# A change to a kernel

A Trainium2 kernel in raw Bass. Each change is traced through the code before it is run; then its result is given, and at the end why.

## The inputs

From the reference program:

~~~python
kernel_name = 'mk_hybrid_d1_jaxref_r8_df8f7e'
~~~

The reference program's inputs, by name, type and shape:

~~~text
L0_attn_a_hidden_state: float32 [4, 512, 128]
L0_attn_a_Wq: float32 [128, 32]
L0_attn_a_bq: float32 [32]
L0_attn_a_Wk: float32 [128, 32]
L0_attn_a_bk: float32 [32]
L0_attn_a_Wv: float32 [128, 32]
L0_attn_a_bv: float32 [32]
L0_attn_a_Wg: float32 [128, 32]
L0_attn_a_bg: float32 [32]
L0_attn_a_Wo: float32 [32, 128]
L0_attn_a_bo: float32 [128]
L0_attn_b_in_proj_w: float32 [128, 512]
L0_attn_b_conv_w: float32 [256, 4]
L0_attn_b_conv_b: float32 [256]
L0_attn_b_x_proj_w: float32 [256, 40]
L0_attn_b_dt_proj_w: float32 [8, 256]
L0_attn_b_dt_proj_b: float32 [256]
L0_attn_b_A_log: float32 [256, 16]
L0_attn_b_D_skip: float32 [256]
L0_attn_b_out_proj_w: float32 [256, 128]
L0_ffn_Wqkv: float32 [6, 128, 3072]
L0_ffn_q_scale: float32 [6, 64]
L0_ffn_k_scale: float32 [6, 64]
L0_ffn_Wo: float32 [6, 1024, 128]
L0_ffn_ln_g: float32 [6, 128]
L0_ffn_ln_b: float32 [6, 128]
L0_ffn_W1: float32 [6, 128, 682]
L0_ffn_b1: float32 [6, 682]
L0_ffn_W2: float32 [6, 341, 128]
L0_ffn_b2: float32 [6, 128]
~~~

## The kernel

This version passes the check below. Parts that the changes do not touch are left out, as marked.

~~~python
import numpy as np
import concourse.bass as bass
from concourse import mybir
from contextlib import ExitStack
F32 = mybir.dt.float32
F32R = mybir.dt.float32r
BF16 = mybir.dt.bfloat16
I32 = mybir.dt.int32
ALU = mybir.AluOpType
ACT = mybir.ActivationFunctionType
AX = mybir.AxisListType
P = 128
B, T, D = 4, 512, 128
EPS = 1e-5
DEPTH, HEADS, DH, WIN = 6, 16, 64, 32
# ... lines 16 to 20 left out
TILES = T // P
# ... lines 22 to 27 left out
PHASE = DEPTH * B
# ... lines 29 to 31 left out
MASKED = -1e30
# ... lines 33 to 36 left out
NST, DIN, RANK, CONV = 16, 256, 8, 4
BC = 2 * NST
SHIFT = 2 * (CONV - 1)
# ... lines 40 to 44 left out
def cnt(it, per_unit, j, k=0):
    return it * (TILES * per_unit) + (per_unit * j + k)
# ... lines 47 to 50 left out
def build(nc, a):
    ctx = ExitStack()
    with ctx:
# ... lines 54 to 76 left out
        psum = ctx.enter_context(nc.psum_tensor("psum", [P, 8, CH], F32))
        proj_ps = [psum[:, 0, :], psum[:, 1, :]]
        tr_ps = [psum[:, 2, :], psum[:, 3, :]]
        s_ps = [psum[:, 4, :], psum[:, 5, :]]
        o_ps = [psum[:, 6, :], psum[:, 7, :]]
# ... lines 82 to 97 left out
        live["w2"] = sb("w2", [P, 3, D])
# ... lines 99 to 153 left out
        gla_kv = [s_ps[1], o_ps[0], o_ps[1], tr_ps[0]]
        fctx.close()
        def mamba_buffers():
            mb = {}
            mb["win"] = fsb("mb_in_w", [P, 2 * DIN])
            mb["taps"] = fsb("mb_taps", [P, CONV, DIN])
# ... lines 160 to 195 left out
        S = {n: sem(n) for n in (
            "xs_hi", "xs_lo", "wstaged", "whi_done", "wconv", "qkv_mm", "sq_done", "m_done", "red_done",
            "seed", "newton", "add_done", "rot_done", "v_ev", "vp0", "vp1", "vp2", "vp3", "pn_done", "oT_ev", "qkT_mm",
            "qkT_ev", "s_mm", "max_done", "sub_done", "den_sum", "exp1_done", "exp0_done", "den_done", "pT_mm", "pT_ev",
            "o_mm", "wo_in", "w1_in", "w2_in", "vec_in", "qks_in", "rots_done", "d1_mm", "d1_ev",
            "d2_mm", "xc_ev", "d3_mm", "logv_done", "rstd_done", "xn1", "xn2", "d4_mm",
            "gelu_done", "h_done", "hidden_done", "d5_mm", "stream")}
        N = {n: sem("norm_" + n) for n in (
            "center_mm", "sq", "centered", "var_mm", "var", "log", "seed", "newton", "diag", "spread_mm")}
        ln_done = [sem("ln0_done"), S["stream"], sem("ln2_done"), sem("ln3_done")]
        vp_sem = [S["vp0"], S["vp1"], S["vp2"], S["vp3"]]
        def pe_proj(it, u, c, layer):
# ... lines 208 to 218 left out
            nc.tensor.matmul(proj_ps[c % 2], xh, wh, start=True, stop=False)
            nc.tensor.matmul(proj_ps[c % 2], xh, wl, start=False, stop=False)
            nc.tensor.matmul(proj_ps[c % 2], xl, wh, start=False, stop=True).then_inc(S["qkv_mm"], 1)
        def pe_qk_t(it, u, after, groups):
            for g in groups:
# ... lines 224 to 226 left out
                elif after:
# ... lines 228 to 233 left out
        def pe_probs_t(it, u, qk_after):
            for g in range(2):
                nc.tensor.wait_ge(S["pn_done"], cnt(it, 2, u, 2))
                if qk_after:
                    nc.tensor.wait_ge(S["qkT_ev"], cnt(it, 4, u + 1, g + 3))
                else:
                    wait(nc.tensor, S["pT_ev"], cnt(it, 2, u - 1, g + 1))
                for i in range(4):
                    hp = 4 * g + i
                    last = nc.tensor.transpose(tr_ps[g][:, i * P:(i + 1) * P],
                                               m["p"][:, hp, :, :].rearrange("p a k -> p (a k)"),
                                               ident[:, :])
                last.then_inc(S["pT_mm"], 1)
        def pe_scores(it, u, half):
            t = u % TILES
            if half == 0:
                nc.tensor.wait_ge(S["qkT_ev"], cnt(it, 4, u, 4))
                for g in range(2):
                    wait(nc.tensor, S["exp1_done" if g else "sub_done"], cnt(it, 1, u))
                    nc.tensor.matmul(s_ps[g], onehot[64 * g:64 * g + 64, 1 if t == 0 else 0, :],
                                     maskrow[64 * g:64 * g + 64, :], start=True, stop=False,
                                     skip_group_check=True)
            for hp in range(4 * half, 4 * half + 4):
                for par in range(2):
                    rows = slice(64 * par, 64 * par + 64)
                    for w in range(WPT):
                        last = nc.tensor.matmul(
                            s_ps[par][WIN * w:WIN * w + WIN, 64 * hp:64 * hp + 64],
                            m["qt"][rows, hp, WIN * w:WIN * w + WIN],
                            m["kt"][rows, hp, t * P + WIN * w:t * P + WIN * w + 2 * WIN],
                            start=False, stop=True, skip_group_check=True)
                    if hp == HP - 1:
                        last.then_inc(S["s_mm"], 1)
        def pe_pv(it, u, half):
            for hp in range(4 * half, 4 * half + 4, 2):
                for w in range(WPT):
                    for j in range(2):
                        for par in range(2):
                            rows = slice(64 * par, 64 * par + 64)
                            last = nc.tensor.matmul(
                                o_ps[par][64 * j:64 * j + 64, P * (hp // 2) + WIN * w:P * (hp // 2) + WIN * w + WIN],
                                m["vp"][rows, u % TILES, w, DH * (hp + j):DH * (hp + j) + DH],
                                m["pt"][rows, hp + j, WIN * w:WIN * w + WIN],
# ... lines 277 to 285 stand in the diff
        def pe_pv_banks(e, u):
            if u == 0:
                nc.tensor.wait_ge(S["xc_ev"], 2 * (e + 1))
                nc.tensor.wait_ge(S["logv_done"], e + 1)
            elif u == 1:
                nc.tensor.wait_ge(S["h_done"], 2 * e + 1)
            elif u == 2:
                nc.tensor.wait_ge(S["hidden_done"], e + 1)
            else:
                nc.tensor.wait_ge(S["stream"], B + e + 1)
        def pe_wo(it, u, out=o_ps[0]):
            t = u % TILES
            if t == 0:
                nc.tensor.wait_ge(S["wo_in"], ((it + u // TILES) // B + 1) * 16)
            nc.tensor.wait_ge(S["oT_ev"], cnt(it, 2, u, 2))
            for hp in range(HP):
                last = nc.tensor.matmul(out[:, 0:P], m["wo"][:, hp, :], m["ot"][:, hp, :],
                                        start=(hp == 0), stop=(hp == HP - 1))
            last.then_inc(S["d1_mm"], 1)
        def pe_center(e, out=o_ps[0]):
            nc.tensor.wait_ge(S["d1_ev"], cnt(e, 1, TILES))
            nc.tensor.matmul(out, center[:, :], xf[:, e % B, 0:T], start=True, stop=True).then_inc(S["d2_mm"], 1)
        def pe_var(e, out=o_ps[1]):
            nc.tensor.wait_ge(S["xc_ev"], 2 * (e + 1))
            nc.tensor.matmul(out, mean[:, :], ln_sq[:, :], start=True, stop=True).then_inc(S["d3_mm"], 1)
        def pe_up(e, j, added_):
            if j == 0:
                nc.tensor.wait_ge(S["w1_in"], (e // B + 1) * 16)
                nc.tensor.wait_ge(S["xn2"], e + 1)
            if j > 0:
                nc.tensor.wait_ge(S["h_done"], 2 * e + j)
                nc.tensor.wait_ge(S["gelu_done"], 3 * e + j)
            if j < 2:
                nc.tensor.wait_ge(S["d1_ev"], added_)
            at, n = DT_TILES[j]
# ... lines 321 to 332 stand in the diff
            if j == 0:
                nc.tensor.wait_ge(S["xn2"], e + 1)
                nc.tensor.wait_ge(S["logv_done"], e + 1)
            if j == 2:
                nc.tensor.wait_ge(S["h_done"], 2 * e + 1)
                nc.tensor.wait_ge(S["gelu_done"], 3 * e + 1)
            at, n = DT_TILES[j]
            nc.tensor.matmul(tail_ps[j][1][:n, :], m["w1"][:, DI + at:DI + at + n], m["xn"][:, :], start=True, stop=True)
            nc.tensor.matmul(tail_ps[j][0][:n, :], m["w1"][:, at:at + n], m["xn"][:, :],
                             start=True, stop=True).then_inc(S["d4_mm"], 1)
        def pe_tail_down(e):
            nc.tensor.wait_ge(S["hidden_done"], e + 1)
            for j, (_, n) in enumerate(DT_TILES):
                last = nc.tensor.matmul(tail_ps[1][0], m["w2"][:n, j, :], m["h"][:n, j, :], start=(j == 0), stop=(j == 2))
            last.then_inc(S["d5_mm"], 1)
        def pe_norm_center(b, out):
            nc.tensor.wait_ge(x_ready, 2 * B + b + 1)
            wait(nc.tensor, ln_done[2], b)
            nc.tensor.matmul(out, center[:, :], xm[:, b, :], start=True, stop=True).then_inc(N["center_mm"], 1)
        def pe_norm_var(b, out):
            nc.tensor.wait_ge(N["sq"], b + 1)
            for t in range(TILES):
                last = nc.tensor.matmul(out[:, t:t + 1], norm_sq[:, t * P:(t + 1) * P], mean[:, 0:1], start=True, stop=True)
            last.then_inc(N["var_mm"], 1)
        def pe_norm_spread(b, out):
            nc.tensor.wait_ge(N["diag"], b + 1)
            nc.tensor.matmul(out, mean[:, :], norm_sq[:, :], start=True, stop=True).then_inc(N["spread_mm"], 1)
        def pe_body(layer, j, mlp, ahead, norm=False):
            it = layer * B + j
            for u in range(TILES):
                two, three = layer + (j + (u + 2) // TILES) // B, layer + (j + (u + 3) // TILES) // B
                added_ = cnt(it, 1, u)
# ... lines 365 to 375 stand in the diff
                if proj:
                    pe_proj(it, u + 2, 3, two)
                if mlp and u == 0:
# ... lines 379 to 389 stand in the diff
                    pe_norm_center(0, proj_ps[0])
                if proj:
                    pe_proj(it, u + 2, 4, two)
                if mlp and u == 0:
                    pe_var(it - 1)
                if mlp and u == 2:
                    pe_up(it - 1, 2, added_)
                if nxt:
                    pe_scores(it, u + 1, 1)
                if norm and u == 2:
# ... lines 400 to 406 stand in the diff
                pe_pv(it, u, 1)
                if ahead or u + 3 < TILES:
                    pe_proj(it, u + 3, 1, three)
        def pe_ffn(first):
            last, layer = first + PHASE - 1, first // B
            for u in range(2):
                for c in range(NCH):
                    pe_proj(first, u, c, layer)
            pe_qk_t(first, 0, False, range(4))
            pe_scores(first, 0, 0)
            pe_scores(first, 0, 1)
            pe_proj(first, 2, 0, layer)
            pe_proj(first, 2, 1, layer)
            for j in range(B):
                pe_body(layer, j, j > 0, True)
            for l in range(layer + 1, layer + DEPTH - 1):
                for j in range(B):
                    pe_body(l, j, True, True)
# ... lines 425 to 428 left out
            pe_wo(last, 3)
# ... lines 430 to 434 left out
            pe_down(last, cnt(last, 1, TILES))
        def act_square(it, u, c):
            nc.scalar.wait_ge(S["qkv_mm"], cnt(it, NCH, u, c + 1))
            wait(nc.scalar, S["red_done"], cnt(it, QKC, u, c - 1))
            nc.scalar.activation(m["sq"][:, c % 2, :], proj_ps[c % 2], ACT.Square).then_inc(S["sq_done"], 1)
        def act_v(it, u, c):
# ... lines 441 to 444 left out
            nc.scalar.activation(
                m["v"][:, u % 2, :, 256 * c:256 * c + 256].rearrange("p a (i e) -> p i a e", e=DH),
                proj_ps[c % 2].rearrange("p (i a e) -> p i a e", a=2, e=DH), ACT.Copy).then_inc(S["v_ev"], 1)
        def act_out_t(it, u):
            nc.scalar.wait_ge(S["o_mm"], cnt(it, 2, u, 2))
            wait(nc.scalar, S["d1_mm"], cnt(it, 1, u))
            for g in range(2):
                nc.scalar.activation(m["ot"][:, 4 * g:4 * g + 4, :], o_ps[g].rearrange("p (i q) -> p i q", i=4), ACT.Copy)\
                    .then_inc(S["oT_ev"], 1)
# ... lines 454 to 469 left out
        def act_exp_odd(it, u):
# ... lines 471 to 473 left out
            for hp in range(HP):
                last = nc.scalar.activation(m["p"][:, hp, 1, :], s_ps[1][:, 2 * WIN * hp:2 * WIN * (hp + 1)], ACT.Exp,
                                            bias=m["mx"][:, 1, hp:hp + 1],
                                            accum_out=m["den"][:, 1, hp:hp + 1])
            last.then_inc(S["exp1_done"], 1)
        def act_exp_even(it, u):
            nc.scalar.wait_ge(S["sub_done"], cnt(it, 1, u, 1))
            nc.scalar.activation(m["p"][:, :, 0, :], m["p"][:, :, 0, :], ACT.Exp)\
                .then_inc(S["exp0_done"], 1)
        def act_center(e, src=o_ps[0]):
            nc.scalar.wait_ge(S["d2_mm"], e + 1)
            wait(nc.scalar, S["xn1"], e)
            nc.scalar.activation(ln_xc[:, :], src, ACT.Copy).then_inc(S["xc_ev"], 1)
            wait(nc.scalar, S["d5_mm"], e)
            nc.scalar.activation(ln_sq[:, :], src, ACT.Square).then_inc(S["xc_ev"], 1)
        def act_norm_square(b, src):
            nc.scalar.wait_ge(N["center_mm"], b + 1)
            wait(nc.scalar, N["spread_mm"], b)
            nc.scalar.activation(norm_sq[:, :], src, ACT.Square).then_inc(N["sq"], 1)
            nc.scalar.activation(xf[:, b, 1:1 + T], src, ACT.Copy).then_inc(N["centered"], 1)
# ... lines 494 to 500 left out
        def act_rstd(e, src=o_ps[1]):
# ... lines 502 to 506 left out
        def act_gelu(e, j, src=o_ps[1]):
# ... lines 508 to 517 left out
        def act_xs(it, u):
            t, b = u % TILES, (it + u // TILES) % B
            wait(nc.scalar, S["qkv_mm"], cnt(it, NCH, u - 1))
            nc.scalar.wait_ge(S["stream"], it + u // TILES + 1)
# ... lines 522 to 525 left out
            nc.scalar.activation(m["wh"][:, (k // 4) % 2, bass.ds((k % 4) * WQ, WQ)], m["wst"][:, 0, :], ACT.Copy)\
                .then_inc(S["whi_done"], 1)
        def act_body(layer, j, mlp, ahead, more, norm=False):
            it = layer * B + j
            for u in range(TILES):
                proj, nxt = ahead or u + 2 < TILES, ahead or u + 1 < TILES
                if ahead or u + 3 < TILES:
                    act_xs(it, u + 3)
                if nxt:
                    act_qk_t(it, u + 1, (0, 1))
                if proj:
                    act_square(it, u + 2, 2)
                if nxt:
                    act_qk_t(it, u + 1, (2, 3))
                if proj:
                    act_square(it, u + 2, 3)
                if mlp and u == 0:
                    act_center(it - 1)
# ... lines 544 to 551 stand in the diff
                    act_rstd(it - 1)
                if u == 0 and more:
                    act_weights(it)
                if mlp and u == 2:
                    act_gelu(it - 1, 2)
                if mlp and u in (1, 2):
                    nc.scalar.preload_act_table_set("natural_log_exp_and_others")
                if proj:
                    act_v(it, u + 2, 1)
                if ahead or u + 3 < TILES:
                    act_square(it, u + 3, 0)
                if norm and u == 2:
                    act_norm_square(0, proj_ps[0])
                if nxt:
                    act_exp_odd(it, u + 1)
                    act_exp_even(it, u + 1)
                if norm and u == 2:
                    act_norm_seed(0, proj_ps[1])
# ... lines 570 to 572 left out
        def act_ffn(first):
            last = first + PHASE - 1
# ... lines 575 to 599 left out
            act_center(last)
# ... lines 601 to 611 left out
        def dve_rotate(layer, j, u, chunks):
# ... lines 613 to 615 left out
            for c in chunks:
                o = 2 * DH * (c // 2)
                ps = proj_ps[c % 2].rearrange("p (h e) -> p h e", e=DH).unsqueeze(1).to_broadcast([P, 2, HC, DH])
# ... lines 619 to 644 left out
        def dve_softmax_in(it, u):
            V.wait_ge(S["s_mm"], cnt(it, 2, u, 2))
            wait(V, S["exp1_done"], cnt(it, 1, u))
# ... lines 648 to 652 left out
            V.tensor_tensor(m["p"][:, :, 0, :], s_ps[0].rearrange("p (h k) -> p h k", k=2 * WIN),
                            m["mx"][:, 0, :].unsqueeze(2).to_broadcast([P, HP, 2 * WIN]), ALU.add)\
                .then_inc(S["sub_done"], 1)
        def dve_den(it, u):
# ... lines 657 to 660 left out
            V.wait_ge(S["exp1_done"], cnt(it, 1, u, 1))
            wait(V, S["pn_done"], cnt(it, 2, u - 1))
            V.reciprocal(m["rden"][:, u % 2, :, :], m["den"][:, :, :]).then_inc(S["den_done"], 1)
        def stream(b):
            return ((slice(0, 64), xf[0:64, b, 0:T]), (slice(64, 128), xf[64:128, b, 1:1 + T]))
        def dve_wo(it, u, src=o_ps[0]):
            b, at = (it + u // TILES) % B, u % TILES * P
            V.wait_ge(S["d1_mm"], cnt(it, 1, u, 1))
            low, high = xf[0:64, b, at:at + P], xf[64:128, b, 1 + at:1 + at + P]
            V.tensor_tensor(low, src[0:64, 0:P], low, ALU.add)
            V.tensor_tensor(high, src[64:128, 0:P], high, ALU.add).then_inc(S["d1_ev"], 1)
        def dve_norm(e):
            V.wait_ge(S["vec_in"], (e // B + 1) * 16)
            V.wait_ge(S["rstd_done"], e + 1)
            wait(V, S["d4_mm"], 3 * e)
            V.scalar_tensor_tensor(m["xn"][:, :], ln_xc[:, :], m["vec"][:, 0:1], ln_rstd[:, :], ALU.mult, ALU.mult)\
                .then_inc(S["xn1"], 1)
            V.wait_ge(S["xn1"], e + 1)
            V.tensor_scalar(m["xn"][:, :], m["xn"][:, :], m["vec"][:, 1:2], None, ALU.add).then_inc(S["xn2"], 1)
        def dve_hidden(e, j, src=o_ps[0]):
# ... lines 681 to 685 left out
        def dve_down(e, src=o_ps[0]):
            V.wait_ge(S["d5_mm"], e + 1)
            V.wait_ge(S["d1_ev"], cnt(e, 1, TILES))
            for rows, x in stream(e % B):
                last_ = V.scalar_tensor_tensor(x, src[rows, :], m["vec"][rows, 8:9], x, ALU.add, ALU.add)
            last_.then_inc(S["stream"], 1)
        def dve_sum(b):
            V.wait_ge(S["stream"], PHASE + b + 1)
            for rows, x in stream(b):
                last = V.tensor_tensor(xm[rows, b, :], xm[rows, b, :], x, ALU.add)
            last.then_inc(x_ready, 1)
        def dve_norm_scale(b, rs):
            V.wait_ge(N["spread_mm"], b + 1)
            V.wait_ge(N["centered"], b + 1)
            V.memset(xpad[0:64, b, SHIFT - 1:SHIFT], 0.0).then_inc(ms["zero"], 1)
            V.tensor_tensor(xf[:, b, 1:1 + T], xf[:, b, 1:1 + T], rs, ALU.mult).then_inc(ln_done[2], 1)
        def dve_body(layer, j, mlp, ahead, norm=False):
            it = layer * B + j
            for u in range(TILES):
                proj, nxt, prev = ahead or u + 2 < TILES, ahead or u + 1 < TILES, mlp or u > 0
                if proj:
                    dve_rotate(layer, j, u + 2, (0,))
# ... lines 708 to 718 stand in the diff
                if mlp and u == 1:
# ... lines 720 to 726 stand in the diff
                if mlp and u == 2:
                    dve_hidden(it - 1, 2)
                if nxt:
                    dve_softmax_in(it, u + 1)
                if norm and u >= 2:
                    dve_sum(u - 1)
                if mlp and u == 0:
                    dve_norm(it - 1)
                if u == 0 and ahead and j == B - 1:
                    dve_tables(layer + 1, 0)
                if u == 2 and ahead and j == B - 1:
                    dve_tables(layer + 1, 1)
        def dve_weights(it):
            k = it + B
            par, at = (k // 4) % 2, (k % 4) * WQ
            V.wait_ge(S["wstaged"], (k + 1) * 16)
            hi = m["wh"][:, par, bass.ds(at, WQ)]
            V.tensor_scalar(hi, m["wst"][:, 0, :], 1.0, None, ALU.mult).then_inc(S["whi_done"], 1)
# ... lines 745 to 747 left out
        def dve_ffn(first):
            last, layer = first + PHASE - 1, first // B
# ... lines 750 to 765 left out
            dve_wo(last, 3)
            dve_norm(last)
            for j in range(3):
                dve_hidden(last, j)
            dve_down(last)
# ... lines 771 to 800 left out
        def pool_rotate(it, u, norm, xs):
            qk = m["qk"][:, u % 2, :]
            wait(G, S["qkT_mm"], cnt(it, 4, u - 1))
            for c in range(QKC):
# ... lines 805 to 810 left out
                if norm and c == 0:
# ... lines 812 to 822 left out
            G.wait_ge(N["var"], b + 1)
            G.wait_ge(N["seed"], b + 1)
            G.tensor_tensor(t_, y, y, ALU.mult).then_inc(N["newton"], 1)
            G.wait_ge(N["newton"], 4 * b + 1)
            G.tensor_tensor(t_, t_, var, ALU.mult).then_inc(N["newton"], 1)
            G.wait_ge(N["newton"], 4 * b + 2)
            G.tensor_scalar(t_, t_, -0.5 * P, 1.5 * P, ALU.mult, ALU.add).then_inc(N["newton"], 1)
            G.wait_ge(N["newton"], 4 * b + 3)
            G.tensor_tensor(y, y, t_, ALU.mult).then_inc(N["newton"], 1)
            G.wait_ge(N["newton"], 4 * b + 4)
            G.tensor_tensor(norm_sq[:, :].rearrange("p (t q) -> p t q", t=TILES),
                            ident[:, :].unsqueeze(1).to_broadcast([P, TILES, P]),
                            y.unsqueeze(2).to_broadcast([P, TILES, P]), ALU.mult).then_inc(N["diag"], 1)
        def pool_body(layer, j, ahead, more, norm=False):
            it = layer * B + j
            for u in range(TILES):
                if ahead or u + 2 < TILES:
                    pool_rotate(it, u + 2, True, ahead or u + 3 < TILES)
# ... lines 841 to 846 stand in the diff
        def pool_ffn(first):
            layer = first // B
            G.wait_ge(zeroed, 3)
            pool_xs(first, 0)
            pool_xs(first, 1)
            pool_rotate(first, 0, False, False)
            pool_xs(first, 2)
            pool_rotate(first, 1, False, False)
            for j in range(B):
                pool_body(layer, j, True, True)
            for l in range(layer + 1, layer + DEPTH - 1):
                for j in range(B):
                    pool_body(l, j, True, True)
            for j in range(B):
                pool_body(layer + DEPTH - 1, j, j < B - 1, j < B - 1 or first == 0, first == 0 and j == B - 1)
        SP = nc.sync
        def sp_pairs(it, u):
            t = u % TILES
# ... lines 865 to 891 left out
        def sp_w2(layer):
            l = layer % DEPTH
            wait(SP, S["d5_mm"], layer * B)
            SP.dma_start(m["w2"][:, 0:2, :], a["W2"][l, 0:2 * P, :].rearrange("(j p) n -> p j n", p=P))\
                .then_inc(S["w2_in"], 16)
            SP.dma_start(m["w2"][0:DI - 2 * P, 2, :], a["W2"][l, 2 * P:DI, :]).then_inc(S["w2_in"], 16)
            SP.wait_ge(S["stream"], B + layer * B)
# ... lines 899 to 946 left out
        def act_ln(stage):
            n = LN_ORDER[stage] * B
            for b in range(B):
                nc.scalar.wait_ge(lnc_mm, n + b + 1)
                if stage % 2:
                    for rows, x in stream(b):
# ... lines 953 to 963 left out
        def dve_ln(stage):
            n = LN_ORDER[stage] * B
            def scale(b):
                V.wait_ge(ln_spread, n + b + 1)
                if stage % 2:
                    for rows, x in stream(b):
# ... lines 970 to 986 left out
        def dve_add(stage):
            V.wait_ge(S["stream"], B + PHASE * stage)
            for b in range(B):
                for rows, x in stream(b):
# ... lines 991 to 996 left out
        def pe_gla():
            nc.tensor.wait_ge(gs["in"], 16 * len(GLA_IN))
            nc.tensor.wait_ge(ln_done[0], B)
            banks = [proj_ps[0], proj_ps[1], tr_ps[0], tr_ps[1]]
# ... lines 1001 to 1007 left out
            nc.tensor.matmul(s_ps[0], gb["zero"][:, :], gb["v"][:, :], start=True, stop=False)
            def gather(v, r):
                nc.tensor.wait_ge(gs["sq"], v + 1)
                nc.tensor.wait_ge(gs["gather_sel"], v + 1)
                nc.tensor.matmul(s_ps[0], gb["gather"][:, r, :], gb["sq"][:, r, :], start=False, stop=False)\
                    .then_inc(gs["sum_mm"], 1)
            def spread(v, r, first=False):
# ... lines 1015 to 1017 left out
                nc.tensor.matmul(proj_ps[r % 2], gb["spread"][:, r, :, :].rearrange("p b k -> p (b k)"), gb["v"][:, :],
# ... lines 1019 to 1029 left out
            nc.tensor.matmul(s_ps[0], gb["zero"][:, :], gb["v"][:, :], start=False, stop=True).then_inc(gs["sum_mm"], 1)
# ... lines 1031 to 1036 left out
        def act_gla():
            nc.scalar.wait_ge(gs["in"], 16 * len(GLA_IN))
            banks = [proj_ps[0], proj_ps[1], tr_ps[0], tr_ps[1]]
# ... lines 1040 to 1060 left out
            nc.scalar.activation(gb["o"][:, :], s_ps[0], ACT.Copy).then_inc(gs["o_ev"], 1)
        def dve_gla():
            V.memset(gb["zero"][:, :], 0.0).then_inc(gs["zero"], 1)
            V.wait_ge(gs["proj_ev"], 4)
            def one(v, r, first=False):
# ... lines 1066 to 1068 left out
                V.tensor_tensor(gla_kv[r], proj_ps[r % 2], gb["k"][:, :], ALU.mult).then_inc(gs["kv"], 1)
# ... lines 1070 to 1103 left out
        def sp_mamba(sp):
            sp.wait_ge(S["qkT_mm"], cnt(PHASE, 4, 0))
            sp.wait_ge(S["rot_done"], cnt(PHASE, QKC, 0))
            sp.dma_start(mb["taps"][:], a["mb_taps"].to_broadcast([P, CONV, DIN])).then_inc(ms["in"], 16)
# ... lines 1108 to 1111 left out
        T_ = nc.tensor
        def mb_conv(b, j, taps):
            if 0 in taps:
                T_.wait_ge(ms["zero"], b + 1)
                T_.wait_ge(ln_done[2], b + 1)
            if 0 in taps and b > 0:
                T_.wait_ge(ms["delta"], 2 * b)
                if j == 1 and b > 1:
                    T_.wait_ge(x_ready, 3 * B + b - 1)
            for k in taps:
                last = T_.matmul(front[j], mb["wt"][:, k, P * j:P * j + P], xpad[:, b, k:k + T],
                                 start=(k == 0), stop=(k == CONV - 1))
            if CONV - 1 in taps:
                last.then_inc(ms["conv_mm"], 1)
        def mb_gate(b, j):
            T_.wait_ge(ms["u_ev"], 2 * b + j + 1)
            T_.matmul(front[j], mb["win"][:, DIN + P * j:DIN + P * j + P], xf[:, b, 1:1 + T], start=True, stop=True)\
                .then_inc(ms["z_mm"], 1)
        def mb_x_proj(b):
            T_.wait_ge(ms["u_ev"], 2 * b + 2)
            T_.wait_ge(ms["z_ev"], 2 * b + 1)
            for j in range(2):
                last = T_.matmul(front[0], mb["xw"][:, j, :], mb["u"][:, j, :], start=(j == 0), stop=(j == 1))
            last.then_inc(ms["xd_mm"], 1)
        def mb_dt_proj(b, j):
            T_.wait_ge(ms["low"], b + 1)
            if j == 0:
                T_.wait_ge(ms["z_ev"], 2 * b + 2)
            else:
                T_.wait_ge(ms["rest"], b + 1)
            T_.matmul(dt_ps[j], mb["dtw"][:, P * j:P * j + P], mb["xdt"][:, :], start=True, stop=True)\
                .then_inc(ms["dt_mm"], 1)
        def mb_spread(s):
            b, n = divmod(s, NST)
            if n == 0:
                T_.wait_ge(ms["lo"], b + 1)
            if s >= 2:
                T_.wait_ge(ms["h"], 2 * s - 2)
            T_.matmul(mb_b[s % 2], mb["bc"][:, n, :], mb["parts"][:, b % 2, :], start=True, stop=True)\
                .then_inc(ms["b_mm"], 1)
            wait(T_, ms["c_ev"], s)
            T_.matmul(mb_c, mb["bc"][:, NST + n, :], mb["parts"][:, b % 2, :], start=True, stop=True)\
                .then_inc(ms["c_mm"], 1)
        def mb_skip(b):
            wait(T_, ms["yo"], 2 * b)
            for j in range(2):
                last = T_.matmul(mb_y[j], mb["skip"][:, j, :], mb["u"][:, j, :], start=True, stop=False)
            last.then_inc(ms["skip_mm"], 1)
        def mb_state_sum(s, j):
            T_.wait_ge(ms["hc"], 2 * s + j + 1)
            T_.matmul(mb_y[j], ident[:, :], mb["hc"][:, s % 2, j, :], start=False, stop=(s % NST == NST - 1))\
                .then_inc(ms["y_mm"], 1)
        def mb_out(b):
            T_.wait_ge(ms["yo"], 2 * b + 2)
            T_.wait_ge(ms["delta"], 2 * min(b + 2, B))
            for j in range(2):
                last = T_.matmul(out_ps, mb["wout"][:, j, :], mb["yo"][:, j, :], start=(j == 0), stop=(j == 1))
# ... lines 1169 to 1196 stand in the diff
            for s in range(STEPS_M):
                b, n = divmod(s, NST)
                if n == 1:
                    mb_skip(b)
                if s > 0:
                    mb_state_sum(s - 1, 0)
                if s + 1 < STEPS_M:
                    mb_spread(s + 1)
                if s > 0:
                    mb_state_sum(s - 1, 1)
                if n == 1 and b > 0:
                    mb_out(b - 1)
                if b + 1 < B:
                    if n == 0 and b == 0:
                        T_.wait_ge(ms["delta"], 2)
                        pe_norm_center(3, front[0])
                    if n == 1 and b == 0:
                        pe_norm_var(3, front[1])
                    if n == 2 and b == 0:
                        pe_norm_spread(3, front[1])
                    if n == (2 if b == 0 else 0):
                        if b == 0:
                            T_.wait_ge(N["centered"], B)
                        mb_conv(b + 1, 0, (0, 1))
                    if n == (3 if b == 0 else 2):
                        mb_conv(b + 1, 0, (2, 3))
                    if n == (4 if b == 0 else 3):
                        if b == 0:
                            T_.wait_ge(ln_done[2], B)
                        mb_conv(b + 1, 1, (0, 1))
                    if n == (5 if b == 0 else 4):
                        mb_conv(b + 1, 1, (2, 3))
# ... lines 1229 to 1270 left out
        def mb_relu_back(b, j):
            A_.wait_ge(ms["relu"], 2 * b + j + 1)
            A_.wait_ge(ms["poly"], 2 * QUADS * b + 2 * (QUADS - 1) + j + 1)
            A_.activation(dt_ps[j], mb["rl"][:, j, :], ACT.Copy).then_inc(ms["quad"], 1)
        def mb_decay(s):
            b, n = divmod(s, NST)
            for j in range(2):
                if n == 0:
                    A_.wait_ge(ms["delta"], 2 * b + j + 1)
                if s >= 2:
                    A_.wait_ge(ms["h"], 2 * s + j - 3)
                A_.activation(mb["da"][:, s % 2, j, :], mb["dl"][:, b % 2, j, :], ACT.Exp,
                              scale=mb["a"][:, j, n:n + 1]).then_inc(ms["da"], 1)
            if n == 7 and b + 1 < B:
                mb_silu(b + 1)
                A_.preload_act_table_set("natural_log_exp_and_others")
            A_.wait_ge(ms["c_mm"], s + 1)
            wait(A_, ms["hc"], 2 * (s - 1))
# ... lines 1289 to 1297 stand in the diff
            mb_silu(0)
            act_gelu(e, 0, tail_ps[0][1])
            act_gelu(e, 1, tail_ps[1][1])
            mb_first_part(0)
            act_gelu(e, 2, tail_ps[2][1])
            A_.wait_ge(ms["cols"], 2 + QUADS)
            mb_middle_part(0)
            for j in range(2):
                mb_dt_exp(0, j)
            for i in range(QUADS):
# ... lines 1308 to 1313 stand in the diff
            for s in range(STEPS_M):
                b, n = divmod(s, NST)
                mb_decay(s)
                if s == 1:
                    act_norm_square(3, front[0])
                if s == 2:
                    act_norm_seed(3, front[1])
                if b + 1 < B:
                    if n == 7:
                        mb_first_part(b + 1)
                    if n == 8:
                        mb_middle_part(b + 1)
                    if n == 9:
                        mb_dt_exp(b + 1, 0)
                    if n == 10:
                        mb_dt_exp(b + 1, 1)
                        mb_quad(b + 1, 0, 0)
                        mb_quad(b + 1, 0, 1)
                    if n in (11, 12, 13):
                        mb_quad(b + 1, n - 10, 0)
                        mb_quad(b + 1, n - 10, 1)
                    if n == 14:
                        mb_relu_back(b + 1, 0)
                        mb_relu_back(b + 1, 1)
        def dve_mamba():
            e = PHASE - 1
# ... lines 1340 to 1347 stand in the diff
            V.tensor_scalar(mb["a"][:, :, :], mb["a"][:, :, :], -1.0, None, ALU.mult).then_inc(ms["cols"], 1)
            def rest_part(b):
                V.wait_ge(ms["hi"], b + 1)
                V.tensor_tensor(mb["rest"][64:P, :], front[0][64:P, :], mb["parts"][64:P, b % 2, :], ALU.subtract)\
                    .then_inc(ms["rest"], 1)
            def last_part(b):
                V.wait_ge(ms["mid"], b + 1)
                V.tensor_tensor(mb["parts"][96:P, b % 2, :], mb["rest"][96:P, :], mb["parts"][96:P, b % 2, :], ALU.subtract)\
                    .then_inc(ms["lo"], 1)
            def poly(b, i, j):
                V.wait_ge(ms["quad"], 2 * (QUADS + 1) * b + 2 * i + j + 1)
                if i > 0:
                    V.wait_ge(ms["poly"], 2 * QUADS * b + 2 * (i - 1) + j + 1)
                V.scalar_tensor_tensor(mb["pl"][:, j, :], dt_ps[j], LOG1P_QUADS[i][1], mb["pl" if i else "e"][:, j, :],
                                       ALU.add, ALU.mult).then_inc(ms["poly"], 1)
            def delta(b, j):
                V.wait_ge(ms["quad"], 2 * (QUADS + 1) * b + 2 * QUADS + j + 1)
                V.wait_ge(ms["poly"], 2 * QUADS * b + 2 * (QUADS - 1) + j + 1)
# ... lines 1366 to 1380 left out
                    V.wait_ge(ms["da"], 2 * s + j + 1)
                    wait(V, ms["hc"], 2 * s + j - 3)
                    V.tensor_tensor_scan(mb["h"][:, s % 2, j, :], mb["da"][:, s % 2, j, :], bu_ps[s % 2][j], 0.0,
                                         ALU.mult, ALU.add).then_inc(ms["h"], 1)
            def gated(b):
                V.wait_ge(ms["z_ev"], 2 * b + 2)
                wait(V, ms["out_mm"], b)
                for j in range(2):
                    V.wait_ge(ms["y_mm"], 2 * NST * b + 2 * (NST - 1) + j + 1)
                    V.tensor_tensor(mb["yo"][:, j, :], mb_y[j], mb["zs"][:, b % 2, j, :], ALU.mult).then_inc(ms["yo"], 1)
            def residual(b):
                V.wait_ge(ms["out_mm"], b + 1)
                V.tensor_tensor(xm[:, b, :], xm[:, b, :], out_ps, ALU.add).then_inc(x_ready, 1)
            dve_hidden(e, 0, tail_ps[0][0])
            dve_hidden(e, 1, tail_ps[1][0])
            rest_part(0)
            dve_hidden(e, 2, tail_ps[2][0])
            last_part(0)
# ... lines 1399 to 1405 stand in the diff
            for j in range(2):
                delta(0, j)
            for s in range(STEPS_M):
                b, n = divmod(s, NST)
                inputs(s)
                if b + 1 < B and n == 8:
                    rest_part(b + 1)
                if b + 1 < B and n == 9:
                    last_part(b + 1)
                scan(s)
                if s == 2:
                    dve_norm_scale(3, front[1])
                if b > 0 and n == 0:
                    gated(b - 1)
                if b > 0 and n == 2:
                    residual(b - 1)
                if b + 1 < B and n in (10, 11, 12, 13):
                    poly(b + 1, n - 10, 0)
                    poly(b + 1, n - 10, 1)
                if b + 1 < B and n == 14:
                    delta(b + 1, 0)
# ... lines 1427 to 1441 stand in the diff
                G.tensor_tensor(mb["du"][:, b % 2, j, :], mb["dl"][:, b % 2, j, :], mb["u"][:, j, :], ALU.mult)\
                    .then_inc(ms["du"], 1)
            pool_norm(1)
            pool_norm(2)
            du(0, 0)
            du(0, 1)
            for s in range(STEPS_M):
                b, n = divmod(s, NST)
                G.wait_ge(ms["c_ev"], s + 1)
                for j in range(2):
                    G.wait_ge(ms["h"], 2 * s + j + 1)
                    wait(G, ms["y_mm"], 2 * s + j - 3)
                    G.tensor_tensor(mb["hc"][:, s % 2, j, :], mb["h"][:, s % 2, j, :], mb["c"][:, s % 2, :], ALU.mult)\
                        .then_inc(ms["hc"], 1)
                if s == 1:
                    pool_norm(3)
                if b + 1 < B and n == NST - 2:
                    du(b + 1, 0)
                    du(b + 1, 1)
# ... lines 1461 to 1465 left out
        def _(sp):
# ... lines 1467 to 1476 left out
            sp_ffn(PHASE)
# ... lines 1478 to 1481 left out
        def _(pe):
# ... lines 1483 to 1496 left out
            pe_ffn(PHASE)
# ... lines 1498 to 1505 left out
        def _(act):
# ... lines 1507 to 1514 left out
            act_ffn(PHASE)
# ... lines 1516 to 1525 left out
        def _(dve):
# ... lines 1527 to 1544 left out
            dve_ffn(PHASE)
            dve_add(2)
        @block.gpsimd
        def _(pool):
            pool_gla()
            pool_ffn(0)
            pool_mamba()
            pool_ffn(PHASE)
def constants():
# ... lines 1554 to 1569 left out
    prev = np.where(tau[:, None] > tau[None, :], MASKED, 0.0)
    own = np.where(tau[:, None] < tau[None, :], MASKED, 0.0)
    maskrow = np.zeros((64, HC, 2 * WIN), np.float32)
    maskrow[:WIN] = np.concatenate([prev, own], 1)[:, None, :]
# ... lines 1574 to 1639 left out
~~~

## The check

Each version is built for the chip and then run in the instruction-level simulator with its race detector on. The run must end, and the outputs must be finite and agree with the reference within bounds. A version can fail by a data race, a semaphore race, a deadlock, NaN or inf, wrong values, a read of memory that it has not written, or a refusal by the build. The simulator fills memory that was never written with NaN and refuses most reads of bytes that still belong to an earlier tile. The race detector takes semaphore waits and drains, with what follows from them, as order. Queue order serves between TensorE's matmuls and transposes, except in the row-tile case below; on another engine it does not order a compute instruction's write after an earlier compute instruction's read, whatever the distance. It also counts as data races, when nothing orders them, two engines on one PSUM bank and 32-partition quadrant, reads included; two matmuls from different row tiles of one tiling mode into one bank and quadrant; and two Pool instructions in which different Q7 cores both read or both write the same 16 partitions, the cores being counted from each operand's start partition. A wait on an engine's compute instruction covers its earlier compute instructions. Most reads of SBUF or PSUM bytes last written under another tensor's name are refused, padding included.

## Change 1, to the kernel above

~~~diff
--- before.py
+++ after.py
@@ -277,9 +277,11 @@
                                 start=True, stop=True)
                             if half == 1 and hp == 6 and w == WPT - 1 and j == 1:
                                 last.then_inc(S["o_mm"], 1)
-        def pe_pv_ready(it, u, mlp):
+        def pe_pv_ready(it, u, mlp, alone):
             nc.tensor.wait_ge(vp_sem[u % TILES], it * PAIRS + PAIRS * (u // TILES + 1))
             nc.tensor.wait_ge(S["pT_ev"], cnt(it, 2, u, 2))
+            if alone:
+                return
             wait(nc.tensor, S["d1_ev"], cnt(it, 1, u))
             if mlp:
                 pe_pv_banks(it - 1, u)
@@ -321,12 +323,12 @@
             nc.tensor.matmul(o_ps[1][:n, :], m["w1"][:, DI + at:DI + at + n], m["xn"][:, :], start=True, stop=True)
             nc.tensor.matmul(o_ps[0][:n, :], m["w1"][:, at:at + n], m["xn"][:, :],
                              start=True, stop=True).then_inc(S["d4_mm"], 1)
-        def pe_down(e, added_):
+        def pe_down(e, added_, out=o_ps[0]):
             nc.tensor.wait_ge(S["d1_ev"], added_)
             nc.tensor.wait_ge(S["w2_in"], (e // B + 1) * 32)
             nc.tensor.wait_ge(S["hidden_done"], e + 1)
             for j, (_, n) in enumerate(DT_TILES):
-                last = nc.tensor.matmul(o_ps[0], m["w2"][:n, j, :], m["h"][:n, j, :], start=(j == 0), stop=(j == 2))
+                last = nc.tensor.matmul(out, m["w2"][:n, j, :], m["h"][:n, j, :], start=(j == 0), stop=(j == 2))
             last.then_inc(S["d5_mm"], 1)
         tail_ps = ((s_ps[0], s_ps[1]), (tr_ps[0], tr_ps[1]), (s_ps[0], s_ps[1]))
         def pe_tail_up(e, j):
@@ -365,11 +367,14 @@
                 proj, nxt, prev = ahead or u + 2 < TILES, ahead or u + 1 < TILES, mlp or u > 0
                 if nxt:
                     pe_qk_t(it, u + 1, prev, (0, 1))
-                if norm and u == 3:
-                    pe_norm_spread(0, proj_ps[1])
                 if proj:
                     pe_proj(it, u + 2, 2, two)
-                if prev:
+                if norm and u == 3:
+                    nc.tensor.wait_ge(S["exp1_done"], cnt(it, 1, u, 1))
+                    pe_down(it - 1, added_ - 1, s_ps[1])
+                    nc.tensor.wait_ge(S["sub_done"], cnt(it, 1, u, 1))
+                    pe_wo(it, u - 1, s_ps[0])
+                elif prev:
                     pe_wo(it, u - 1)
                 if nxt:
                     pe_qk_t(it, u + 1, prev, (2, 3))
@@ -379,11 +384,11 @@
                     pe_center(it - 1)
                 if mlp and u in (1, 2):
                     pe_up(it - 1, u - 1, added_)
-                if mlp and u == 3:
+                if mlp and u == 3 and not norm:
                     pe_down(it - 1, added_)
+                pe_probs_t(it, u, nxt)
                 if norm and u == 3:
-                    pe_norm_center(1, proj_ps[0])
-                pe_probs_t(it, u, nxt)
+                    pe_norm_spread(0, proj_ps[1])
                 if nxt:
                     pe_scores(it, u + 1, 0)
                 if norm and u == 2:
@@ -400,7 +405,7 @@
                     pe_norm_var(0, proj_ps[1])
                 if proj:
                     pe_proj(it, u + 2, 5, two)
-                pe_pv_ready(it, u, mlp)
+                pe_pv_ready(it, u, mlp, norm and u == 3)
                 if ahead or u + 3 < TILES:
                     pe_proj(it, u + 3, 0, three)
                 pe_pv(it, u, 0)
@@ -544,8 +549,6 @@
                 if mlp and u in (1, 2):
                     act_gelu(it - 1, u - 1)
                 act_probs_t(it, u)
-                if norm and u == 3:
-                    act_norm_square(1, proj_ps[0])
                 if proj:
                     act_v(it, u + 2, 0)
                 if mlp and u == 0:
@@ -708,11 +711,13 @@
                 dve_den(it, u)
                 if norm and u == 2:
                     dve_sum(0)
-                if norm and u == 3:
-                    dve_norm_scale(0, proj_ps[1])
                 if proj:
                     dve_rotate(layer, j, u + 2, (1,))
-                if prev:
+                if norm and u == 3:
+                    dve_down(it - 1, s_ps[1])
+                    dve_wo(it, u - 1, s_ps[0])
+                    dve_norm_scale(0, proj_ps[1])
+                elif prev:
                     dve_wo(it, u - 1)
                 if proj:
                     dve_rotate(layer, j, u + 2, (2, 3))
@@ -720,7 +725,7 @@
                     dve_hidden(it - 1, 0)
                 if mlp and u == 2:
                     dve_hidden(it - 1, 1)
-                if mlp and u == 3:
+                if mlp and u == 3 and not norm:
                     dve_down(it - 1)
                 if proj:
                     dve_rnorm(it, u + 2)
@@ -841,6 +846,8 @@
                 else:
                     pool_probs(it, u)
                 if norm and u == 2:
+                    pool_mamba_weights()
+                if norm and u == 3:
                     pool_norm(0)
                 if u == 0 and more:
                     pool_weights(it)
@@ -1169,28 +1176,32 @@
             last.then_inc(ms["out_mm"], 1)
         def pe_mamba():
             e = PHASE - 1
-            pe_norm_var(1, proj_ps[1])
-            pe_wo(e, 3, s_ps[0])
-            pe_norm_spread(1, proj_ps[1])
+            pe_norm_center(1, proj_ps[0])
             mamba_in(T_)
             T_.wait_ge(ms["weights"], 3)
-            T_.wait_ge(S["oT_ev"], cnt(PHASE, 2, 0))
+            T_.wait_ge(S["oT_ev"], cnt(PHASE, 2, 0) - 1)
             mb_conv(0, 0, (0, 1))
+            T_.wait_ge(S["d1_ev"], cnt(PHASE, 1, 0) - 1)
+            pe_wo(e, 3, s_ps[0])
+            mb_conv(0, 0, (2, 3))
             pe_center(e, s_ps[0])
-            pe_norm_center(2, proj_ps[0])
-            mb_conv(0, 0, (2, 3))
+            pe_norm_var(1, proj_ps[1])
+            mb_conv(0, 1, (0, 1))
+            T_.wait_ge(S["stream"], PHASE + B - 1)
             pe_var(e, s_ps[1])
-            mb_conv(0, 1, range(CONV))
-            pe_norm_var(2, proj_ps[1])
+            mb_conv(0, 1, (2, 3))
+            pe_norm_spread(1, proj_ps[1])
             pe_tail_up(e, 0)
             mb_gate(0, 0)
             mb_gate(0, 1)
             pe_tail_up(e, 1)
             mb_x_proj(0)
             pe_tail_up(e, 2)
+            pe_norm_center(2, proj_ps[0])
             mb_dt_proj(0, 0)
             mb_dt_proj(0, 1)
             pe_tail_down(e)
+            pe_norm_var(2, proj_ps[1])
             pe_norm_spread(2, proj_ps[1])
             T_.wait_ge(ln_done[2], 3)
             mb_spread(0)
@@ -1289,9 +1300,9 @@
             A_.activation(mb["c"][:, s % 2, :], mb_c, ACT.Copy).then_inc(ms["c_ev"], 1)
         def act_mamba():
             e = PHASE - 1
+            act_norm_square(1, proj_ps[0])
+            act_center(e, s_ps[0])
             act_norm_seed(1, proj_ps[1])
-            act_center(e, s_ps[0])
-            act_norm_square(2, proj_ps[0])
             act_rstd(e, s_ps[1])
             mamba_in(A_)
             A_.activation(mb["a"][:, :, :], mb["alog"][:, :, :], ACT.Exp).then_inc(ms["a1"], 1)
@@ -1308,6 +1319,8 @@
                 for j in range(2):
                     mb_quad(0, i, j)
                 if i == 0:
+                    act_norm_square(2, proj_ps[0])
+                if i == 1:
                     act_norm_seed(2, proj_ps[1])
             for j in range(2):
                 mb_relu_back(0, j)
@@ -1340,8 +1353,8 @@
             for i, (mid, _) in enumerate(LOG1P_QUADS):
                 V.memset(mb["quad"][:, i:i + 1], mid).then_inc(ms["cols"], 1)
             dve_wo(e, 3, s_ps[0])
+            dve_norm(e)
             dve_norm_scale(1, proj_ps[1])
-            dve_norm(e)
             mamba_in(V)
             V.tensor_scalar(mb["b2"][:, :], mb["cols"][:, :, 1], 2.0, None, ALU.mult).then_inc(ms["cols"], 1)
             V.wait_ge(ms["a1"], 1)
@@ -1399,7 +1412,7 @@
             dve_down(e, tail_ps[1][0])
             dve_sum(3)
             for i in range(QUADS):
-                if i == 2:
+                if i == 3:
                     dve_norm_scale(2, proj_ps[1])
                 for j in range(2):
                     poly(0, i, j)
@@ -1427,15 +1440,15 @@
                     delta(b + 1, 1)
             gated(B - 1)
             residual(B - 1)
-        def pool_mamba():
+        def pool_mamba_weights():
             mamba_in(G)
-            e = PHASE - 1
             G.tensor_tensor(mb["wt"][:, :, :], mb["taps"][:, :, :],
                             mb["win"][:, 0:DIN].unsqueeze(1).to_broadcast([P, CONV, DIN]), ALU.mult)\
                 .then_inc(ms["weights"], 1)
             for j in range(2):
                 G.tensor_tensor(mb["skip"][:, j, :], ident[:, :], mb["cols"][:, j, 2:3].to_broadcast([P, P]), ALU.mult)\
                     .then_inc(ms["weights"], 1)
+        def pool_mamba():
             def du(b, j):
                 G.wait_ge(ms["delta"], 2 * b + j + 1)
                 wait(G, ms["bu"], 2 * NST * (b - 1))
~~~

### Trace

1. The hunks in order.
 - `pe_pv_ready` gains `alone`, which skips the `d1_ev` wait and `pe_pv_banks` (o_ps banks 6, 7).
 - `pe_down` gains `out`.
 - `pe_body`, norm and u == 3: `pe_down` goes to s_ps[1] (bank 5) and `pe_wo(it, 2)` to s_ps[0] (bank 4), after waits on `exp1_done` and `sub_done`. `pe_norm_spread(0)` moves after `pe_probs_t`, and `pe_norm_center(1)` leaves.
 - `act_body` loses `act_norm_square(1)`.
 - `dve_body` at u == 3 runs `dve_down`, `dve_wo`, `dve_norm_scale(0)` in that order.
 - `pool_body` runs `pool_mamba_weights` at u == 2 and `pool_norm(0)` at u == 3.
 - `pe_mamba`, `act_mamba`, `dve_mamba` and `pool_mamba` are reordered.

2. Values. The norm body is the last one of the first phase: PHASE = 24, it = 23, e = 23, TILES = 4. At u = 3, `added_` = cnt(23,1,3) = 95. Here `ahead` is false, so `proj` and `nxt` are false at u = 3, and `proj` is false at u = 2.

3. Can `pe_down(22, 94, s_ps[1])` start before the data exist? It waits `d1_ev` >= 94, `w2_in`, and `hidden_done` >= 23. The third hidden chunk comes from `dve_hidden(22, 2)` at u = 2. Count of `d1_ev`: unit k of 23 gives 92 + k + 1. In body u, `dve_wo(it, u-1)` adds unit u-1, so after body u = 2 the value is 94. The wait is reachable.

4. Bank 5 readers: `act_exp_odd(23, 3)` reads s_ps[1] and increments `exp1_done` to cnt(23,1,3,1) = 96; the new wait is `exp1_done` >= cnt(it,1,u,1) = 96. The max over s_ps[1] in the left-out lines of `dve_softmax_in` precedes the bias that exp uses, so it is covered through that bias. Bank 4: `sub_done` >= 96, given by the `tensor_tensor` that reads s_ps[0]. Both banks are drained before the new writes.

5. Does an engine deadlock arise? ACT at u = 2 issues `act_exp_odd(23,3)`, then `act_norm_seed(0, proj_ps[1])`, which needs `var_mm`; PE issued `pe_norm_var(0)` at u = 2. DVE at u = 3 runs `dve_den`, then `dve_down(22, s_ps[1])`: `d5_mm` >= 23 from `pe_down`; `d1_ev` >= cnt(22,1,4) = 92, already true. Next `dve_wo(23, 2, s_ps[0])` waits `d1_mm` >= 95, from `pe_wo(23, 2)`. `pe_wo` waits `oT_ev` >= cnt(23,2,2,2) = 190, produced by `act_out_t(23,2)` from `o_mm`. In act_body the `act_out_t` placement is in left-out lines; PE had `pe_wo` at this same position before, so its supply is unaltered.

6. Then `dve_norm_scale(0)` waits `spread_mm` >= 1 and `centered` >= 1. PE issues `pe_norm_spread(0)` after `pe_probs_t(23, 3, False)`. That needs `pn_done` >= cnt(23,2,3,2) = 194-2... exactly 23*8+6+2 = 192, from probability normalisation on Pool (`pool_probs`, else branch) or DVE in unseen lines. `pool_norm(0)` now stands after `pool_probs(23,3)`, and supplies `diag`. `pool_probs` needs `den_done` from `dve_den`, which precedes `dve_norm_scale`. `pe_probs_t` also waits `pT_ev` >= cnt(23,2,2,g+1), old. There is no circle.

7. Does `alone` drop a needed order? PV at u = 3 writes o_ps 6, 7. The previous users: `act_out_t(23,2)` read both, covered because `pe_wo(23,2)` waited `oT_ev` >= 190 on PE earlier. MLP users: `pe_up(22, 2)` outputs in o_ps, read by `dve_hidden` and gelu. `pe_down` waited `hidden_done` >= 23, whose producer reads o_ps[0] and follows gelu of o_ps[1]. `dve_wo(23,1)` read o_ps[0]: `d1_ev` >= 94 waited in `pe_down`. But o_ps at u = 2: pv(2) came after `pe_up(22,2)` and has waited `hidden_done` already. Bank 7's center and var users are older. Closed.

8. Is the `d1_ev`/`stream` order on xf sound? `dve_down(22)` touches batch 2; `dve_wo(23)` touches batch 3, and `dve_norm_scale(0)` batch 0. No overlap.

9. norm_sq and Pool. `pool_norm(0)` follows `var` and `seed`, then writes norm_sq; `var_mm` of batch 0 must have read norm_sq first, and `N["var"]` comes from evacuated var data. `act_norm_square(1)` waits `spread_mm` >= 1 before overwriting norm_sq. That writes after PE's read. `act_norm_square(2)` waits `spread_mm` >= 2.

10. `pool_mamba_weights` at u = 2 of body 23 calls `mamba_in(G)`, which waits on the `ms["in"]` loads. The load is by `sp_mamba`: `sp.wait_ge(S["qkT_mm"], cnt(PHASE,4,0))` = 384 and `rot_done` >= cnt(24, QKC, 0). `qkT_mm` 384 is reached when `pe_qk_t(23, 3, ..., (2,3))` finishes, which PE issues at u = 2. Does that depend on Pool work queued later? `pool_rotate(23,3)` belongs to u = 1. So at Pool u = 2 the rotation is done. `pool_probs(23,2)` precedes. PE at u = 2 before qk_t (2,3) needs `pe_wo(23,1)` only. The Pool stall thus resolves. Buffers: mb "win" and "taps" alias freed FFN space through `fsb` after `fctx.close()`; the DMAs already wait for qk buffers to be free at the old place. The destinations of `mb["wt"]` and `mb["skip"]` are written by Pool and are the question.

11. What do `wt` and `skip` overlay? Allocation lines 160 to 195 are left out. Formerly they were written after `pool_body(23)` finished, hence after `pool_probs(23,3)` only; PE may still have been reading `m["p"]`, `m["pt"]`, `m["vp"]`. So the author placed them where Pool-side completion plus `mamba_in` covered it. Now they are written two steps earlier, after `pool_probs(23,2)`, while `qkT_mm` >= 384 holds. If they lie over qk or x-split buffers, they are free by then. Overlay on p, pt or vp is not shown, and the change keeps the `sp_mamba` waits as they were.

12. Waits in `pe_mamba`. Before: `oT_ev` >= 192 ahead of `mb_conv(0,0)`. Now `oT_ev` >= 191. Conv writes front[0], with front unseen. If front is o_ps, then `act_out_t(23,3)` g = 0 reads o_ps[0], which gives 191, and g = 1 reads o_ps[1], which gives 192. `mb_conv(0,0)` needs only front[0] = o_ps[0]; `pe_wo(23,3)` then waits `oT_ev` >= 192 before `mb_conv(0,1)` touches front[1]. That numbering fits exactly.

13. `d1_ev` >= cnt(24,1,0) - 1 = 95 before `pe_wo(23,3,s_ps[0])`: `dve_wo(23,2)` has read bank 4. `pe_center` waits `d1_ev` >= 96, so bank 4 is read before the rewrite. `stream` >= 24 + 4 - 1 = 27 before `pe_var(23, s_ps[1])`: B from the base plus 23 `dve_down`s (e = 0..22) gives 27, consistent with `pe_pv_banks` waiting `stream` >= B + e + 1. So `dve_down(22)` has read bank 5.

14. `pe_norm_center(1, proj_ps[0])` waits `x_ready` >= 10 and `ln_done[2]` >= 1. Suppliers: `dve_sum(1)` at u = 2 (u - 1 = 1) and `dve_norm_scale(0)`. The reader of batch 0 in bank 0, `act_norm_square(0)`, precedes `ln_done[2]` through `centered`. `dve_sum(2)` at u = 3 needs `stream` >= 27, from `dve_down(22)` earlier in the same body. `pe_norm_center(2)` waits `x_ready` >= 11 and `ln_done[2]` >= 2.

15. Cross order in mamba. ACT: square(1), center(23), seed(1), rstd. PE: center(1), conv, wo, conv, pe_center, norm_var(1), conv, var, conv, spread(1), tail_up. Spread(1) needs `pool_norm(1)`, which needs seed(1), which needs norm_var(1) after square(1). DVE: `dve_wo(3)`, `dve_norm(e)` on rstd(e) after pe_var, then scale(1). `mb_conv` waits `ln_done[2]` >= 1 and `zero` >= 1, met in body 23.

16. Tail: `pe_norm_center(2)` comes before dt_proj; ACT does square(2) after quad i = 0, which follows `mb_dt_exp`, needing dt_proj. PE continues to tail_down and norm_var(2), which waits `sq` >= 3. `pe_tail_down` waits `hidden_done` >= 24, from DVE before its poly loop. Seed(2) follows quad i = 1. `mb_quad(0,1)` needs poly i = 0, and DVE reaches that after `dve_sum(3)`. Scale(2) stands at i = 3; quad(0,2) waits poly 1, quad(0,3) waits poly 2: all before scale(2). `ln_done[2]` >= 3 gates `mb_spread(0)`. No circle.

17. `dve_down(23, tail_ps[1][0])` reads tr_ps[0]; ACT's dt banks are unseen and unchanged. `proj_ps[1]` for spread(0) follows `act_norm_seed(0)`, reached through `diag`. For var(1), scale(0) read bank 1 before `ln_done[2]` = 1, on which center(1) waited. For var(2), `pe_norm_center(2)` waited 2.

18. Weighing. The riskiest new accesses are Pool's early `wt`/`skip` writes, whose overlay is in left-out lines, and the s_ps reuse, which the `exp1_done`, `sub_done`, `stream` and `d1_ev` waits close with exact counts. No printed line gives a failure. The forecast is a pass, with the overlay as the remaining doubt.

Verdict before the run: it passes the check (chance of passing: 69 in 100).

### Result

The version passed the check.

## Why change 1 passed

A near version deadlocked:

~~~text
DeadlockException: Deadlock detected!
simulate(): machine quiescent with 5 timeline(s) still parked — deadlock:
  Core 0: PE waits for DVE, DVE waits for PE.
  The program has branches, so an instruction said to be still to come may never run.
  Core 0: PE is stuck at I-24798 (EventSemaphore, just before kernel.py:331): d1_ev (Sem203) is 94 and must be >= 95. DVE I-64069 (TensorTensor, kernel.py:674) would add 1, but comes 4 instructions after I-64064, where DVE is stuck; 97 more instructions would add to it.
[cut]
~~~

From that version to this one:

~~~diff
--- before.py
+++ after.py
@@ -372,5 +372,5 @@
                 if norm and u == 3:
                     nc.tensor.wait_ge(S["exp1_done"], cnt(it, 1, u, 1))
-                    pe_down(it - 1, added_, s_ps[1])
+                    pe_down(it - 1, added_ - 1, s_ps[1])
                     nc.tensor.wait_ge(S["sub_done"], cnt(it, 1, u, 1))
                     pe_wo(it, u - 1, s_ps[0])
~~~

The easiest place to break is the new queue order in the norm body at u == 3, with it = 23. There `added_` = cnt(23,1,3) = 95. DVE issues `dve_down(it - 1, s_ps[1])` before `dve_wo(it, u - 1, s_ps[0])`, and only that second call raises `d1_ev` from 94 to 95. `dve_down` first waits `d5_mm` >= 23, which PE raises at the end of `pe_down`.

The call `pe_down(it - 1, added_ - 1, s_ps[1])` therefore asks for 94, which `dve_wo(23, 1)` has already supplied in trip u == 2.

The near version passed `added_`. Its message shows PE stuck with `d1_ev` at 94 and needing 95, the add being in DVE's I-64069, which comes after I-64064, where DVE is stuck. The message does not name that wait; it is likely `d5_mm`. Each engine then waits for the other. The rule comes from the code and the message: a wait must not need an increment that its own engine's partner issues only after being released.

Asking one less loses no cover. `pe_down` now writes s_ps[1], whose reader the `exp1_done` wait covers. For `o_ps`, PE already waited `d1_ev` >= 94 and `hidden_done` >= 23 in `pe_pv_ready` at u == 2, and `pe_wo` waits `oT_ev` >= 190 before the next PV.

On a chip. No chip run of this version is shown, and a pass in the simulator leaves that open.

The trace in hindsight. The forecast was right. Step 3 decided it, by counting 94 as the value after u = 2; step 5 set out the DVE order, though neither step spelled out the cycle that 95 would close.

Step 5, "at this same position": `pe_wo` now follows two new waits and `pe_down`. Step 7, "Bank 7's center and var users": `pe_center` writes o_ps[0], which is bank 6, and only `pe_var` writes bank 7; both are older, so the conclusion stands. Step 10, "needs `pe_wo(23,1)` only": `pe_qk_t(23, 3, prev, (0, 1))` also precedes, with waits left out. Step 11, "two steps earlier": the weights move from after trip u = 3 into trip u = 2, from behind `pool_probs(23,3)` to behind `pool_probs(23,2)`, one unit.

Steps 4, 11, 12 and 16 rested on left-out lines (the max, the overlay, `front`, `mb_quad`). The pass shows the simulator found no race or stale read in the overlay of `wt` and `skip`.

To carry over. When a change reorders two consumers on one engine, recount each producer's wait value against what that engine has issued before its own wait, as with `added_ - 1` here; then check which older wait still covers the banks.
